# First full version: a three-stage software-pipelined macaron block (tree FFN, gated linear recurrence, tree FFN) on raw engine queues with hand-placed semaphores and rotating PSUM banks

A Trainium2 kernel in raw Bass, reviewed for correctness before it was run.

## The reference

~~~python
import numpy as np
import jax
import jax.numpy as jnp
def _softmax(x, axis=-1):
    return jax.nn.softmax(x, axis=axis)
def _gelu(x):
    return jax.nn.gelu(x, approximate=True)
def _silu(x):
    return jax.nn.silu(x)
def _sigmoid(x):
    return jax.nn.sigmoid(x)
def _layernorm(x, axis=-1, eps=1e-05):
    m = jnp.mean(x, axis=axis, keepdims=True)
    v = jnp.var(x, axis=axis, keepdims=True)
    return (x - m) / jnp.sqrt(v + eps)
def _scatter_add(tgt, idx, src, axis=0):
    return tgt.at[idx].add(src)
def _segment_sum(src, seg, n):
    return jax.ops.segment_sum(src, seg, n)
kernel_name = 'mk_macaron_d1_jaxref_r2_359466'
def setup_inputs(seed: int=0):
    np.random.seed(seed)
    _w = jnp.asarray
    def _L0_attn_setup():
        import jax, jax.numpy as jnp
        import numpy as np
        DIM = 512
        MULT = 1
        HID = DIM * MULT
        C = 8.0
        key = jax.random.key(seed)
        k_x, k_wa, k_wx, k_lam = jax.random.split(key, 4)
        B, T = (8, 2048)
        x = jax.random.normal(k_x, (B, T, DIM), dtype=jnp.float32)
        std = DIM ** (-0.5)
        Wa = jax.random.normal(k_wa, (HID, DIM), dtype=jnp.float32) * std
        Wx = jax.random.normal(k_wx, (HID, DIM), dtype=jnp.float32) * std
        ba = jnp.zeros((HID,), dtype=jnp.float32)
        bx = jnp.zeros((HID,), dtype=jnp.float32)
        lo = float(np.log(0.9 / 0.1))
        hi = float(np.log(0.999 / 0.001))
        Lam = jax.random.uniform(k_lam, (HID,), dtype=jnp.float32, minval=lo, maxval=hi)
        return {'x': x, 'Wa': Wa, 'Wx': Wx, 'ba': ba, 'bx': bx, 'Lam': Lam}
    _L0_attn_in = _L0_attn_setup()
    def _L0_ffn_setup():
        import jax, jax.numpy as jnp
        import numpy as np
        D_MODEL = 512
        DEPTH = 8
        M = 2 ** DEPTH
        N_INTERNAL = M - 1
        B, T = (8, 2048)
        def _leaf_probs(gate):
            BT = gate.shape[0]
            lp = jnp.ones((BT, M), dtype=gate.dtype)
            for level in range(DEPTH):
                n = 2 ** level
                half = M // (2 * n)
                g = gate[:, n - 1:2 * n - 1]
                f = jnp.stack([1.0 - g, g], axis=-1)
                f = jnp.broadcast_to(f[..., None], (BT, n, 2, half))
                lp = lp * f.reshape(BT, M)
            return lp
        key = jax.random.key(seed)
        ks = jax.random.split(key, 7)
        x = jax.random.normal(ks[0], (B, T, D_MODEL), dtype=jnp.float32)
        Wq = jax.random.normal(ks[1], (D_MODEL, D_MODEL), dtype=jnp.float32) * 0.02
        routers = jax.random.normal(ks[2], (N_INTERNAL, D_MODEL), dtype=jnp.float32) * 0.02
        leaf_keys = jax.random.normal(ks[3], (M, D_MODEL), dtype=jnp.float32) * 0.02
        leaf_values = jax.random.normal(ks[4], (M, D_MODEL), dtype=jnp.float32) * 0.02
        Wout_w = jax.random.normal(ks[5], (D_MODEL, D_MODEL), dtype=jnp.float32) * 0.02
        Wout_b = jax.random.normal(ks[6], (D_MODEL,), dtype=jnp.float32) * 0.02
        return {'x': x, 'Wq': Wq, 'routers': routers, 'leaf_keys': leaf_keys, 'leaf_values': leaf_values, 'Wout_w': Wout_w, 'Wout_b': Wout_b}
    _L0_ffn_in = _L0_ffn_setup()
    _d = {'L0_attn_x': _L0_attn_in['x'], 'L0_attn_Wa': _L0_attn_in['Wa'], 'L0_attn_Wx': _L0_attn_in['Wx'], 'L0_attn_ba': _L0_attn_in['ba'], 'L0_attn_bx': _L0_attn_in['bx'], 'L0_attn_Lam': _L0_attn_in['Lam'], 'L0_ffn_Wq': _L0_ffn_in['Wq'], 'L0_ffn_routers': _L0_ffn_in['routers'], 'L0_ffn_leaf_keys': _L0_ffn_in['leaf_keys'], 'L0_ffn_leaf_values': _L0_ffn_in['leaf_values'], 'L0_ffn_Wout_w': _L0_ffn_in['Wout_w'], 'L0_ffn_Wout_b': _L0_ffn_in['Wout_b']}
    _x0 = _d['L0_attn_x']
    _d['L0_attn_x'] = jax.random.normal(jax.random.fold_in(jax.random.key(seed), 1), (8, 2048, 512), dtype=_x0.dtype)
    del _x0
    return _d
def reference(L0_attn_x, L0_attn_Wa, L0_attn_Wx, L0_attn_ba, L0_attn_bx, L0_attn_Lam, L0_ffn_Wq, L0_ffn_routers, L0_ffn_leaf_keys, L0_ffn_leaf_values, L0_ffn_Wout_w, L0_ffn_Wout_b):
    def _L0_attn_ref(x, Wa, Wx, ba, bx, Lam):
        import jax, jax.numpy as jnp
        import numpy as np
        DIM = 512
        MULT = 1
        HID = DIM * MULT
        C = 8.0
        r = jax.nn.sigmoid(jnp.einsum('btd,dh->bth', x, Wa) + ba)
        i = jax.nn.sigmoid(jnp.einsum('btd,dh->bth', x, Wx) + bx)
        a = jax.nn.sigmoid(Lam)
        at = a * jnp.exp(-r * jnp.log(jnp.asarray(C, x.dtype)))
        bt = jnp.sqrt(1.0 - at * at) * (i * x)
        def combine(e1, e2):
            a1, b1 = e1
            a2, b2 = e2
            return (a2 * a1, a2 * b1 + b2)
        _, y = jax.lax.associative_scan(combine, (at, bt), axis=1)
        return y
    def _L0_ffn_ref(x, Wq, routers, leaf_keys, leaf_values, Wout_w, Wout_b):
        import jax, jax.numpy as jnp
        import numpy as np
        D_MODEL = 512
        DEPTH = 8
        M = 2 ** DEPTH
        N_INTERNAL = M - 1
        B, T = (8, 2048)
        def _leaf_probs(gate):
            BT = gate.shape[0]
            lp = jnp.ones((BT, M), dtype=gate.dtype)
            for level in range(DEPTH):
                n = 2 ** level
                half = M // (2 * n)
                g = gate[:, n - 1:2 * n - 1]
                f = jnp.stack([1.0 - g, g], axis=-1)
                f = jnp.broadcast_to(f[..., None], (BT, n, 2, half))
                lp = lp * f.reshape(BT, M)
            return lp
        Bv, Tv, d = x.shape
        q = jnp.einsum('btd,ed->bte', x, Wq)
        q_flat = q.reshape(Bv * Tv, d)
        gate = jax.nn.sigmoid(q_flat @ routers.T)
        leaf_prob = _leaf_probs(gate)
        ret = (leaf_prob @ leaf_values).reshape(Bv, Tv, d)
        return jnp.einsum('btd,ed->bte', ret, Wout_w) + Wout_b
    x = L0_attn_x
    x = x + 0.5 * _L0_ffn_ref(_layernorm(x, axis=-1), L0_ffn_Wq, L0_ffn_routers, L0_ffn_leaf_keys, L0_ffn_leaf_values, L0_ffn_Wout_w, L0_ffn_Wout_b)
    x = x + _L0_attn_ref(_layernorm(x, axis=-1), L0_attn_Wa, L0_attn_Wx, L0_attn_ba, L0_attn_bx, L0_attn_Lam)
    x = x + 0.5 * _L0_ffn_ref(_layernorm(x, axis=-1), L0_ffn_Wq, L0_ffn_routers, L0_ffn_leaf_keys, L0_ffn_leaf_values, L0_ffn_Wout_w, L0_ffn_Wout_b)
    return x
_drawn_inputs = setup_inputs
def setup_inputs(seed=0):
    import zlib
    import numpy as np
    out = dict(_drawn_inputs(seed))
    spreads = {'L0_attn_ba': (0.0, 0.8), 'L0_attn_bx': (0.0, 0.577)}
    factors = {'L0_attn_Lam': 8.0,
     'L0_ffn_Wq': 8.0,
     'L0_ffn_routers': 8.0,
     'L0_ffn_leaf_values': 8.0,
     'L0_ffn_Wout_w': 8.0,
     'L0_ffn_Wout_b': 2.965}
    for name, (base, spread) in spreads.items():
        noise = np.random.default_rng([zlib.crc32(name.encode()), seed]).standard_normal(out[name].shape)
        drawn = base * np.exp(spread * noise) if base else spread * noise
        out[name] = jnp.asarray(drawn.astype(out[name].dtype))
    for name, factor in factors.items():
        out[name] = (out[name] * factor).astype(out[name].dtype)
    return out
~~~

## The kernel

A first version; none has passed the check yet.

The kernel runs FFN, recurrence and FFN over 32 groups of 512 tokens. At each step group s is in the first FFN, s-1 in the recurrence and s-2 in the second FFN. Setup folds Wq with the routers and the leaf values with Wout, then splits every weight operand into fp16 high and low halves so that three fp16 products give near-fp32 accuracy. Forty PE jobs per step rotate through the eight PSUM banks, and a release table tells each job which reader must finish first. Sigmoids become tanh, leaf signs are folded into the weights, and power-of-two scales keep everything inside fp16 range.

~~~python
import numpy as np
import concourse.bass as bass
from concourse import mybir
from contextlib import ExitStack
def macaron_kernel(
    nc: bass.Bass,
    x_in: bass.AP,
    w_a: bass.AP,
    w_x: bass.AP,
    b_a: bass.AP,
    b_x: bass.AP,
    lam: bass.AP,
    w_q: bass.AP,
    routers: bass.AP,
    leaf_values: bass.AP,
    w_out: bass.AP,
    b_out: bass.AP,
    out: bass.AP,
):
    fp32, fp16, i32 = mybir.dt.float32, mybir.dt.float16, mybir.dt.int32
    ALU = mybir.AluOpType
    ACT = mybir.ActivationFunctionType
    AX = mybir.AxisListType
    RMAX = bass.bass_isa.ReduceOp.max
    P = 128
    B, T, D = x_in.shape
    NODES = routers.shape[0]
    LEAVES = leaf_values.shape[0]
    HALF = LEAVES // 2
    DEPTH = LEAVES.bit_length() - 1
    KD = D // P
    KL = LEAVES // P
    GT = 512
    TILES = GT // P
    GROUPS = B * T // GT
    PER_SEQ = T // GT
    BANKS = 8
    UNROLL = 4
    FIRST, LOOPS = 4, (GROUPS - 4) // UNROLL - 1
    LAST = FIRST + UNROLL * LOOPS
    assert D == GT and NODES == LEAVES - 1 and KL == 2 and UNROLL % PER_SEQ == 0
    EPS = 1e-5
    LOG_C = float(np.log(8.0))
    XN = 2.0 ** 8
    ROOT = 2.0 ** 7
    HIDDEN_SCALE = ROOT * 2.0 ** (DEPTH - 1)
    TOP = 14
    EXPONENT = 0x7F800000
    ROOT_SCALE = (0.5 / XN) ** 2
    N1_T, Y_T, LOGITS1, N3_T, LEAF1_T, LOGITS3, Y1, LEAF3_T, N2_T = 0, 6, 10, 14, 20, 22, 24, 29, 34
    R_JOB, I_JOB, Y3_JOB = [4, 12, 18, 28], [5, 13, 19, 31], [32, 33, 38, 39]
    JOBS = 40
    Y1_BANK = [(Y1 + t) % BANKS for t in range(TILES)]
    R_BANK, I_BANK, Y3_BANK = ([j % BANKS for j in jobs] for jobs in (R_JOB, I_JOB, Y3_JOB))
    assert JOBS % BANKS == 0
    LOADS = 12
    DVE_SIGN = 1 + (DEPTH - 1)
    DVE_LEAVES = DVE_SIGN + 1
    DVE_SIGN_READ = DVE_LEAVES + 5
    DVE_T1 = DVE_SIGN_READ + 1 + 2 * KD
    DVE_T2 = DVE_T1 + KD
    DVE_PEAK = DVE_T2 + KD + 3 + 8
    x_g = x_in.rearrange("b t d -> (b t) d").rearrange("(g t p) d -> g p t d", t=TILES, p=P)
    out_g = out.rearrange("b t d -> (b t) d").rearrange("(g t p) d -> g p t d", t=TILES, p=P)
    ctx = ExitStack()
    with ctx:
        def sb(name, shape, dt=fp32):
            return ctx.enter_context(nc.sbuf_tensor(name, shape, dt))
        def sem(name):
            return ctx.enter_context(nc.semaphore(name))
        bank = [ctx.enter_context(nc.psum_tensor(f"bank{i}", [P, 512], fp32)) for i in range(BANKS)]
        x_rows = [sb(f"x_rows{i}", [P, TILES, D]) for i in range(2)]
        res = [sb(f"res{i}", [P, TILES, D]) for i in range(UNROLL)]
        norm1 = sb("norm1", [P, TILES, D])
        norm2 = sb("norm2", [P, TILES, D])
        norm3 = sb("norm3", [P, TILES, D])
        n1h, n1l = sb("n1h", [P, KD, GT], fp16), sb("n1l", [P, KD, GT], fp16)
        n3h, n3l = sb("n3h", [P, KD, GT], fp16), sb("n3l", [P, KD, GT], fp16)
        n2h = [sb(f"n2h{i}", [P, KD, GT], fp16) for i in range(2)]
        n2l = [sb(f"n2l{i}", [P, KD, GT], fp16) for i in range(2)]
        n2f = sb("n2f", [P, KD, GT])
        gate1, gate3 = sb("gate1", [P, TILES, LEAVES]), sb("gate3", [P, TILES, LEAVES])
        prob1, prob3 = sb("prob1", [P, TILES, HALF]), sb("prob3", [P, TILES, HALF])
        leaf1, leaf3 = sb("leaf1", [P, TILES, LEAVES]), sb("leaf3", [P, TILES, LEAVES])
        leaf1h, leaf1l = sb("leaf1h", [P, KL, GT], fp16), sb("leaf1l", [P, KL, GT], fp16)
        leaf3h, leaf3l = sb("leaf3h", [P, KL, GT], fp16), sb("leaf3l", [P, KL, GT], fp16)
        tanh_r = [sb(f"tanh_r{i}", [P, GT]) for i in range(2)]
        tanh_i = [sb(f"tanh_i{i}", [P, GT]) for i in range(2)]
        decay = sb("decay", [P, KD, GT])
        root = sb("root", [P, KD, GT])
        state = sb("state", [P, KD, GT])
        carry = sb("carry", [P, KD])
        wah, wal = sb("wah", [P, KD, D], fp16), sb("wal", [P, KD, D], fp16)
        wxh, wxl = sb("wxh", [P, KD, D], fp16), sb("wxl", [P, KD, D], fp16)
        w1h, w1l = sb("w1h", [P, KD, LEAVES], fp16), sb("w1l", [P, KD, LEAVES], fp16)
        w2h, w2l = sb("w2h", [P, KL, D], fp16), sb("w2l", [P, KL, D], fp16)
        ident = sb("ident", [P, P])
        minus_half = sb("minus_half", [P, TILES])
        stats = [sb(f"stats{n}", [P, TILES, nc.vector.BN_STATS_DIM]) for n in (1, 2, 3)]
        moments = [sb(f"moments{n}", [P, TILES, nc.vector.BN_AGGR_DIM]) for n in (1, 2, 3)]
        var_eps = [sb(f"var_eps{n}", [P, TILES]) for n in (1, 2, 3)]
        rstd = [sb(f"rstd{n}", [P, TILES]) for n in (1, 2, 3)]
        neg_mean = [sb(f"neg_mean{n}", [P, TILES]) for n in (1, 2, 3)]
        ba_half, bx_half = sb("ba_half", [P, KD]), sb("bx_half", [P, KD])
        lam_col, log_a = sb("lam_col", [P, KD]), sb("log_a", [P, KD])
        lam_abs, lam_exp, lam_ln = sb("lam_abs", [P, KD]), sb("lam_exp", [P, KD]), sb("lam_ln", [P, KD])
        sign_row, one = sb("sign_row", [1, P]), sb("one", [1, 1])
        sign = sb("sign", [P, 1])
        peak, peak_all, w_scale, w_inv, act_scale = (sb(n, [P, 4]) for n in (
            "peak", "peak_all", "w_scale", "w_inv", "act_scale"))
        W_A, W_X, W_1, W_2 = range(4)
        ffn_scale, root_bias = sb("ffn_scale", [P, 1]), sb("root_bias", [P, 1])
        wq_s, wout_s, wout_t = res[0], res[1], res[2]
        routers_t = res[3][:, 0:2, :].rearrange("p a n -> p (a n)").rearrange("p (k n) -> p k n", k=KD)
        leaves_t = res[3][:, 2:4, :].rearrange("p a n -> p (a n)").rearrange("p (k n) -> p k n", k=KD)
        routers_s = root[:, 0:2, :]
        even_s, odd_s = root[:, 2, :], root[:, 3, :]
        wa_s, wx_s = decay, state
        w1_s = norm3[:, 0:2, :].rearrange("p a n -> p (a n)").rearrange("p (k n) -> p k n", k=KD)
        w2_s = norm3[:, 2:4, :]
        bias_s = norm2[:, 0, :]
        abs_s = n2f
        loaded_w = sem("loaded_w")
        loaded_x = [sem("loaded_x0"), sem("loaded_x1")]
        stored = [sem(f"stored{i}") for i in range(UNROLL)]
        setup_pool, setup_pe, setup_act, weights_ready = map(sem, (
            "setup_pool", "setup_pe", "setup_act", "weights_ready"))
        setup_dve, passed = sem("setup_dve"), sem("waits_passed")
        n1_t, n2_t, n3_t = map(sem, ("n1_transposed", "n2_transposed", "n3_transposed"))
        logits1, logits3 = map(sem, ("logits1", "logits3"))
        leaf1_t, leaf3_t = map(sem, ("leaf1_transposed", "leaf3_transposed"))
        ffn1, ffn3 = map(sem, ("ffn1_out", "ffn3_out"))
        r_out, i_out, y_t = map(sem, ("r_preact", "i_preact", "y_transposed"))
        n1_hi, n2_hi, n3_hi = map(sem, ("n1_hi", "n2_hi", "n3_hi"))
        tanh1, tanh3 = map(sem, ("gates1", "gates3"))
        leaf1_hi, leaf3_hi = map(sem, ("leaf1_hi", "leaf3_hi"))
        r_tanh, i_tanh, decayed, squared, rest = map(sem, (
            "r_tanh", "i_tanh", "decayed", "squared", "one_minus_square"))
        rooted = sem("rooted")
        n1_lo, n2_lo, n3_lo = map(sem, ("n1_lo", "n2_lo", "n3_lo"))
        leaf1_lo, leaf3_lo = map(sem, ("leaf1_lo", "leaf3_lo"))
        added1, added2, added3 = map(sem, ("added1", "added2", "added3"))
        stat = [sem(f"stat{n}") for n in (1, 2, 3)]
        moment = [sem(f"moment{n}") for n in (1, 2, 3)]
        tree1, tree3 = sem("tree1"), sem("tree3")
        gated, scaled, scanned = map(sem, ("gated", "scaled", "scanned"))
        carried = sem("carried")
        row_scale = [sem(f"row_scale{n}") for n in (1, 2, 3)]
        normed = [sem(f"normed{n}") for n in (1, 2, 3)]
        TREE = 2 * (DEPTH - 1) + 1
        RELEASES = [None] * JOBS
        for lag, jobs, release in (
                (0, range(N1_T, N1_T + KD), n1_lo), (1, R_JOB, r_tanh), (1, I_JOB, i_tanh),
                (2, range(Y_T, Y_T + TILES), added2), (0, range(LOGITS1, LOGITS1 + 2), tanh1),
                (2, range(N3_T, N3_T + KD), n3_lo), (0, range(LEAF1_T, LEAF1_T + KL), leaf1_lo),
                (2, range(LOGITS3, LOGITS3 + 2), tanh3), (0, range(Y1, Y1 + TILES), added1),
                (2, range(LEAF3_T, LEAF3_T + KL), leaf3_lo), (2, Y3_JOB, added3),
                (0, range(N2_T, N2_T + KD), n2_lo)):
            for k, job in enumerate(jobs):
                assert RELEASES[job] is None
                RELEASES[job] = (lag, release, len(jobs), k)
        block = ctx.enter_context(nc.Block())
        def wait(eng, semaphore, per_group, g, k):
            if isinstance(g, int) and (g < 0 or per_group * g + k <= 0):
                return
            eng.wait_ge(semaphore, per_group * g + k)
        def pass_waits(eng):
            eng.sem_inc(passed, 1)
        def steps(eng, emit):
            def at(s):
                emit(s, s % UNROLL, s < GROUPS, 1 <= s <= GROUPS, 2 <= s, s + 1 < GROUPS)
            for s in range(FIRST):
                at(s)
            with eng.Fori(0, LOOPS) as i:
                for k in range(UNROLL):
                    emit(UNROLL * i + (FIRST + k), (FIRST + k) % UNROLL, True, True, True, True)
            for s in range(LAST, GROUPS + 2):
                at(s)
        @block.sync
        def _(sp):
            sp.dma_start(x_rows[0][:, :, :], x_g[0, :, :, :]).then_inc(loaded_x[0], 16)
            sp.dma_start(x_rows[1][:, :, :], x_g[1, :, :, :]).then_inc(loaded_x[1], 16)
            def load(g, parity):
                wait(sp, added1, TILES, g - 2, TILES)
                sp.dma_start(x_rows[parity][:, :, :], x_g[g, :, :, :]).then_inc(loaded_x[parity], 16)
            def store(g, slot):
                for h in range(2):
                    wait(sp, added3, TILES, g, 2 * h + 2)
                    sp.dma_start(out_g[g, :, 2 * h:2 * h + 2, :], res[slot][:, 2 * h:2 * h + 2, :])\
                      .then_inc(stored[slot], 16)
            def step(s, m, a, b, c, n):
                if not isinstance(s, int) or s + 2 < GROUPS:
                    load(s + 2, m % 2)
                if c:
                    store(s - 2, (m - 2) % UNROLL)
            steps(sp, step)
            for slot in range(UNROLL):
                sp.wait_ge(stored[slot], 32 * (GROUPS // UNROLL))
        @block.gpsimd
        def _(pool):
            nc.gpsimd.memset(ident[:, :], 0.0).then_inc(setup_pool, 1)
            nc.gpsimd.memset(minus_half[:, :], -0.5).then_inc(setup_pool, 1)
            pool.wait_ge(setup_pool, 2)
            nc.gpsimd.affine_select(out=ident[:, :], in_=ident[:, :], compare_op=ALU.not_equal, fill=1.0,
                                    base=0, pattern=[[-1, P]], channel_multiplier=1).then_inc(setup_pool, 1)
            pool.wait_ge(setup_dve, DVE_PEAK)
            nc.gpsimd.partition_all_reduce(peak_all[:, :], peak[:, :], P, RMAX).then_inc(setup_pool, 1)
            def normalise(n, rows, g, into, free):
                mv = moments[n]
                wait(pool, moment[n], TILES, g, TILES)
                wait(pool, normed[n], TILES, g, 0)
                pass_waits(pool)
                nc.gpsimd.tensor_scalar(var_eps[n][:, :], mv[:, :, 1], XN ** -2, EPS * XN ** -2,
                                        ALU.mult, ALU.add).then_inc(row_scale[n], 1)
                nc.gpsimd.tensor_scalar(neg_mean[n][:, :], mv[:, :, 0], -1.0, 0.0,
                                        ALU.mult, ALU.add).then_inc(row_scale[n], 1)
                wait(pool, row_scale[n], 3, g, 2)
                nc.gpsimd.tensor_tensor(rstd[n][:, :], var_eps[n][:, :], minus_half[:, :],
                                        ALU.pow).then_inc(row_scale[n], 1)
                wait(pool, row_scale[n], 3, g, 3)
                wait(pool, free, KD, g, 0)
                pass_waits(pool)
                for t in range(TILES):
                    nc.gpsimd.tensor_scalar(into[:, t, :], rows[:, t, :], neg_mean[n][:, t:t + 1],
                                            rstd[n][:, t:t + 1], ALU.add, ALU.mult).then_inc(normed[n], 1)
            pool.wait_ge(weights_ready, 1)
            normalise(0, x_rows[0], 0, norm1, n1_t)
            def step(s, m, a, b, c, n):
                if c:
                    normalise(2, res[(m - 2) % UNROLL], s - 2, norm3, n3_t)
                if n:
                    normalise(0, x_rows[(m + 1) % 2], s + 1, norm1, n1_t)
                if a:
                    normalise(1, res[m], s, norm2, n2_t)
            steps(pool, step)
        @block.scalar
        def _(act):
            act.dma_start(wa_s[:, :, :], w_a.rearrange("(k p) h -> p k h", p=P)).then_inc(loaded_w, 16)
            act.dma_start(wx_s[:, :, :], w_x.rearrange("(k p) h -> p k h", p=P)).then_inc(loaded_w, 16)
            act.dma_start(routers_s[:, 0, :], routers[0:P, :]).then_inc(loaded_w, 16)
            act.dma_start(routers_s[0:NODES - P, 1, :], routers[P:NODES, :]).then_inc(loaded_w, 16)
            halves = leaf_values.rearrange("(k two) d -> two k d", two=2)
            act.dma_start(even_s, halves[0, :, :]).then_inc(loaded_w, 16)
            act.dma_start(odd_s, halves[1, :, :]).then_inc(loaded_w, 16)
            act.dma_start(wq_s[:, :, :], w_q.rearrange("(k p) d -> p k d", p=P)).then_inc(loaded_w, 16)
            act.dma_start(wout_s[:, :, :], w_out.rearrange("(k p) d -> p k d", p=P)).then_inc(loaded_w, 16)
            act.dma_start(bias_s, b_out.rearrange("(a d) -> a d", a=1).to_broadcast([P, D]))\
               .then_inc(loaded_w, 16)
            with nc.allow_non_contiguous_dma(reason="512 biases by channel, once"):
                for col, vec in ((ba_half, b_a), (bx_half, b_x), (lam_col, lam)):
                    act.dma_start(col[:, :], vec.rearrange("(c p) -> p c", p=P)).then_inc(loaded_w, 16)
            act.wait_ge(loaded_w, 16 * LOADS)
            nc.scalar.activation(lam_abs[:, :], lam_col[:, :], ACT.Abs).then_inc(setup_act, 1)
            act.wait_ge(setup_act, 1)
            nc.scalar.activation(lam_exp[:, :], lam_abs[:, :], ACT.Exp, scale=-1.0).then_inc(setup_act, 1)
            act.wait_ge(setup_act, 2)
            nc.scalar.activation(lam_ln[:, :], lam_exp[:, :], ACT.Ln, bias=1.0).then_inc(setup_act, 1)
            act.wait_ge(weights_ready, 1)
            def split_hi(src_sem, per, base, g, k, hi, hi_sem):
                wait(act, src_sem, per, g, k + 1)
                nc.scalar.activation(hi, bank[(base + k) % BANKS][:, :], ACT.Copy).then_inc(hi_sem, 1)
            def r_gate(g, c):
                wait(act, r_out, KD, g, c + 1)
                wait(act, decayed, KD, g, c - 1)
                nc.scalar.activation(tanh_r[c % 2][:, :], bank[R_BANK[c]][:, :], ACT.Tanh,
                                     bias=ba_half[:, c:c + 1],
                                     scale=act_scale[:, W_A:W_A + 1]).then_inc(r_tanh, 1)
            def r_decay(g, c):
                wait(act, r_tanh, KD, g, c + 1)
                wait(act, scanned, KD, g - 1, c + 1)
                nc.scalar.activation(decay[:, c, :], tanh_r[c % 2][:, :], ACT.Exp,
                                     bias=log_a[:, c:c + 1], scale=-0.5 * LOG_C).then_inc(decayed, 1)
            def r_root(g, c):
                wait(act, decayed, KD, g, c + 1)
                wait(act, scaled, KD, g - 1, c + 1)
                nc.scalar.activation(root[:, c, :], decay[:, c, :], ACT.Square).then_inc(squared, 1)
                wait(act, squared, KD, g, c + 1)
                nc.scalar.activation(root[:, c, :], root[:, c, :], ACT.Relu, scale=-ROOT_SCALE,
                                     bias=root_bias[:, :]).then_inc(rest, 1)
            def i_gate(g, c):
                wait(act, i_out, KD, g, c + 1)
                wait(act, gated, KD, g, c - 1)
                nc.scalar.activation(tanh_i[c % 2][:, :], bank[I_BANK[c]][:, :], ACT.Tanh,
                                     bias=bx_half[:, c:c + 1],
                                     scale=act_scale[:, W_X:W_X + 1]).then_inc(i_tanh, 1)
            def tree_gates(g, j, logits, base, gates, tanhs, tree):
                wait(act, logits, 2, g, j + 1)
                wait(act, tree, TREE, g, 0)
                nc.scalar.activation(gates[:, 2 * j:2 * j + 2, :].rearrange("p t n -> p (t n)"),
                                     bank[(base + j) % BANKS][:, :], ACT.Tanh,
                                     scale=act_scale[:, W_1:W_1 + 1]).then_inc(tanhs, 1)
            def step(s, m, a, b, c, n):
                ga, gb, gc = s, s - 1, s - 2
                if a:
                    wait(act, logits1, 2, ga, 0)
                    for k in range(KD):
                        split_hi(n1_t, KD, N1_T, ga, k, n1h[:, k, :], n1_hi)
                if b:
                    r_gate(gb, 0)
                    i_gate(gb, 0)
                    r_decay(gb, 0)
                    r_root(gb, 0)
                if a:
                    for j in range(2):
                        tree_gates(ga, j, logits1, LOGITS1, gate1, tanh1, tree1)
                if b:
                    r_gate(gb, 1)
                    i_gate(gb, 1)
                    r_decay(gb, 1)
                    r_root(gb, 1)
                if c:
                    wait(act, logits3, 2, gc, 0)
                    for k in range(KD):
                        split_hi(n3_t, KD, N3_T, gc, k, n3h[:, k, :], n3_hi)
                if b:
                    r_gate(gb, 2)
                    i_gate(gb, 2)
                    r_decay(gb, 2)
                    r_root(gb, 2)
                if a:
                    wait(act, ffn1, TILES, ga, 0)
                    for k in range(KL):
                        split_hi(leaf1_t, KL, LEAF1_T, ga, k, leaf1h[:, k, :], leaf1_hi)
                if c:
                    for j in range(2):
                        tree_gates(gc, j, logits3, LOGITS3, gate3, tanh3, tree3)
                if b:
                    r_gate(gb, 3)
                    r_decay(gb, 3)
                    r_root(gb, 3)
                if c:
                    wait(act, ffn3, TILES, gc, 0)
                    for k in range(KL):
                        split_hi(leaf3_t, KL, LEAF3_T, gc, k, leaf3h[:, k, :], leaf3_hi)
                if b:
                    i_gate(gb, 3)
                    wait(act, rest, KD, gb, KD)
                    nc.scalar.activation(root[:, :, :], root[:, :, :], ACT.Sqrt).then_inc(rooted, 1)
                if a:
                    wait(act, gated, KD, gb, KD)
                    wait(act, i_out, KD, ga - 2, KD)
                    for k in range(KD):
                        wait(act, n2_t, KD, ga, k + 1)
                        nc.scalar.activation(n2f[:, k, :], bank[(N2_T + k) % BANKS][:, :], ACT.Copy)
                        nc.scalar.activation(n2h[m % 2][:, k, :], bank[(N2_T + k) % BANKS][:, :],
                                             ACT.Copy).then_inc(n2_hi, 1)
            steps(act, step)
        @block.vector
        def _(dve):
            done = [0]
            def link(ins):
                done[0] += 1
                ins.then_inc(setup_dve, 1)
                dve.wait_ge(setup_dve, done[0])
            nc.vector.memset(one[:, :], 1.0)
            nc.vector.memset(root_bias[:, :], ROOT_SCALE)
            link(nc.vector.memset(sign_row[:, :], 1.0))
            for bit in range(DEPTH - 1):
                left = sign_row[0:1, :].rearrange("o (h two l) -> o h two l", two=2, l=2 ** bit)[:, :, 0, :]
                link(nc.vector.tensor_scalar(left, left, -1.0, None, ALU.mult))
            assert done[0] == DVE_SIGN
            dve.wait_ge(loaded_w, 16 * LOADS)
            link(nc.vector.tensor_tensor(odd_s, odd_s, even_s, ALU.subtract))
            assert done[0] == DVE_LEAVES
            link(nc.vector.tensor_scalar(ba_half[:, :], ba_half[:, :], 0.5, None, ALU.mult))
            link(nc.vector.tensor_scalar(bx_half[:, :], bx_half[:, :], 0.5, None, ALU.mult))
            dve.wait_ge(setup_act, 3)
            link(nc.vector.scalar_tensor_tensor(log_a[:, :], lam_col[:, :], 0.0, lam_ln[:, :],
                                                ALU.min, ALU.subtract))
            link(nc.vector.tensor_scalar(log_a[:, :], log_a[:, :], -0.5 * LOG_C, None, ALU.add))
            dve.wait_ge(setup_pe, 1)
            link(nc.vector.tensor_copy(sign[:, :], bank[0][:, 0:1]))
            dve.wait_ge(setup_pe, 2)
            link(nc.vector.memset(routers_t[:, :, NODES:LEAVES], 0.0))
            for k in range(KD):
                link(nc.vector.tensor_copy(routers_t[:, k, 0:NODES], bank[k][:, 0:NODES]))
                link(nc.vector.tensor_copy(leaves_t[:, k, :], bank[KD + k][:, 0:LEAVES]))
            assert done[0] == DVE_T1
            dve.wait_ge(setup_pe, 3)
            for k in range(KD):
                link(nc.vector.tensor_copy(wout_t[:, k, :], bank[k][:, :]))
            assert done[0] == DVE_T2
            dve.wait_ge(setup_pe, 4)
            for k in range(KD):
                link(nc.vector.tensor_copy(w1_s[:, k, :], bank[KD + k][:, 0:LEAVES]))
            dve.wait_ge(setup_pe, 5)
            link(nc.vector.tensor_tensor(w2_s[:, 0, :], bank[0][:, :], bias_s, ALU.add))
            link(nc.vector.tensor_scalar(w2_s[:, 0, :], w2_s[:, 0, :], sign[:, :], 2.0, ALU.mult, ALU.mult))
            link(nc.vector.tensor_scalar(w2_s[:, 1, :], bank[1][:, :], sign[:, :], None, ALU.mult))
            whole = {W_A: (wa_s[:, :, :], wah[:, :, :], wal[:, :, :]),
                     W_X: (wx_s[:, :, :], wxh[:, :, :], wxl[:, :, :]),
                     W_1: (w1_s, w1h[:, :, :], w1l[:, :, :]),
                     W_2: (w2_s, w2h[:, :, :], w2l[:, :, :])}
            for j, (w, _, _) in whole.items():
                a_, n_ = w.shape[1], w.shape[2]
                size = abs_s[:, :, :].rearrange("p a n -> p (a n)")[:, 0:a_ * n_]
                size = size.rearrange("p (a n) -> p a n", a=a_)
                link(nc.vector.scalar_tensor_tensor(size, w, -1.0, w, ALU.mult, ALU.max))
                link(nc.vector.reduce_max(peak[:, j:j + 1], size, AX.XY))
            assert done[0] == DVE_PEAK
            dve.wait_ge(setup_pool, 4)
            link(nc.vector.tensor_scalar(peak_all[:, :], peak_all[:, :], 2.0 ** -96, 2.0 ** 96,
                                         ALU.max, ALU.min))
            link(nc.vector.tensor_scalar(w_inv[:, :].bitcast(i32), peak_all[:, :].bitcast(i32),
                                         EXPONENT, None, ALU.bitwise_and))
            link(nc.vector.tensor_scalar(w_scale[:, :].bitcast(i32), w_inv[:, :].bitcast(i32),
                                         EXPONENT, None, ALU.bitwise_xor))
            link(nc.vector.tensor_scalar(w_scale[:, :], w_scale[:, :], 2.0 ** (TOP - 1), None, ALU.mult))
            link(nc.vector.tensor_scalar(w_inv[:, :], w_inv[:, :], 2.0 ** -TOP, None, ALU.mult))
            link(nc.vector.tensor_scalar(act_scale[:, :], w_inv[:, :], 0.5 / XN, None, ALU.mult))
            link(nc.vector.tensor_scalar(ffn_scale[:, :], w_inv[:, W_2:W_2 + 1],
                                         0.5 / (2.0 * HIDDEN_SCALE), None, ALU.mult))
            for j, (w, hi, lo) in whole.items():
                link(nc.vector.tensor_scalar(hi, w, w_scale[:, j:j + 1], None, ALU.mult))
                for k in range(w.shape[1]):
                    link(nc.vector.scalar_tensor_tensor(lo[:, k, :], w[:, k, :], w_scale[:, j:j + 1],
                                                        hi[:, k, :], ALU.mult, ALU.subtract))
            nc.vector.memset(carry[:, :], 0.0).then_inc(weights_ready, 1)
            def split_lo(hi_sem, per, base, g, k, hi, lo, lo_sem):
                wait(dve, hi_sem, per, g, k + 1)
                nc.vector.tensor_tensor(lo, bank[(base + k) % BANKS][:, :], hi, ALU.subtract)\
                  .then_inc(lo_sem, 1)
            def row_stats(n, g, t, rows):
                nc.vector.bn_stats(stats[n][:, t, :], rows[:, t, :]).then_inc(stat[n], 1)
            def row_moments(n, g):
                wait(dve, normed[n], TILES, g, 0)
                wait(dve, stat[n], TILES, g, TILES)
                pass_waits(dve)
                for t in range(TILES):
                    nc.vector.bn_aggr(moments[n][:, t, :], stats[n][:, t, :]).then_inc(moment[n], 1)
            def add_and_stats(n, g, base, ffn, added, rows_in, rows, scale):
                for t in range(TILES):
                    wait(dve, ffn, TILES, g, t + 1)
                    src = bank[(base + t) % BANKS][:, :]
                    if scale is None:
                        nc.vector.tensor_tensor(rows[:, t, :], src, rows_in[:, t, :], ALU.add).then_inc(added, 1)
                    else:
                        nc.vector.scalar_tensor_tensor(rows[:, t, :], src, scale, rows_in[:, t, :],
                                                       ALU.mult, ALU.add).then_inc(added, 1)
                    if t:
                        wait(dve, added, TILES, g, t)
                        row_stats(n, g, t - 1, rows)
                wait(dve, added, TILES, g, TILES)
                row_stats(n, g, TILES - 1, rows)
                row_moments(n, g)
            def tree(g, gates, probs, leaf, tanhs, tree_sem, leaf_t):
                wait(dve, tanhs, 2, g, 2)
                count = 0
                for level in range(DEPTH - 1):
                    n = 2 ** level
                    t = gates[:, :, n - 1:2 * n - 1]
                    if level:
                        wait(dve, tree_sem, TREE, g, count)
                    if level == DEPTH - 2:
                        wait(dve, leaf_t, KL, g, 0)
                        under = leaf[:, :, 0:HALF]
                    else:
                        under = probs[:, :, 2 * n:4 * n]
                    under = under.rearrange("p t (n two) -> p t n two", two=2)
                    for side, sign_of in ((1, 1.0), (0, -1.0)):
                        if level == 0:
                            nc.vector.tensor_scalar(under[:, :, :, side], t, sign_of, ROOT, ALU.add, ALU.mult)\
                              .then_inc(tree_sem, 1)
                        else:
                            nc.vector.scalar_tensor_tensor(under[:, :, :, side], t, sign_of,
                                                           probs[:, :, n:2 * n], ALU.add, ALU.mult)\
                              .then_inc(tree_sem, 1)
                        count += 1
                wait(dve, tree_sem, TREE, g, count)
                nc.vector.scalar_tensor_tensor(leaf[:, :, HALF:LEAVES], gates[:, :, HALF - 1:NODES], 1.0,
                                               leaf[:, :, 0:HALF], ALU.add, ALU.mult).then_inc(tree_sem, 1)
            def gate_input(g, c):
                wait(dve, i_tanh, KD, g, c + 1)
                if c == 0:
                    wait(dve, y_t, TILES, g, 0)
                nc.vector.scalar_tensor_tensor(state[:, c, :], tanh_i[c % 2][:, :], 1.0, n2f[:, c, :],
                                               ALU.add, ALU.mult).then_inc(gated, 1)
            def scan(g, first):
                wait(dve, rooted, 1, g, 1)
                for c in range(KD):
                    wait(dve, gated, KD, g, c + 1)
                    nc.vector.tensor_tensor(state[:, c, :], state[:, c, :], root[:, c, :], ALU.mult)\
                      .then_inc(scaled, 1)
                if not first:
                    wait(dve, carried, 1, g, 0)
                for c in range(KD):
                    wait(dve, scaled, KD, g, c + 1)
                    nc.vector.tensor_tensor_scan(state[:, c, :], decay[:, c, :], state[:, c, :],
                                                 0.0 if first else carry[:, c:c + 1],
                                                 ALU.mult, ALU.add).then_inc(scanned, 1)
                wait(dve, scanned, KD, g, KD)
                nc.vector.tensor_copy(carry[:, :], state[:, :, GT - 1]).then_inc(carried, 1)
            def finish(g, rows, tiles):
                for t in tiles:
                    wait(dve, ffn3, TILES, g, t + 1)
                    nc.vector.scalar_tensor_tensor(rows[:, t, :], bank[Y3_BANK[t]][:, :], ffn_scale[:, :],
                                                   rows[:, t, :], ALU.mult, ALU.add).then_inc(added3, 1)
            def input_stats(g, parity):
                if isinstance(g, int):
                    dve.wait_ge(loaded_x[parity], 16 * (g // 2 + 1))
                else:
                    dve.wait_ge(loaded_x[parity], 8 * (g - parity) + 16)
                for t in range(TILES):
                    row_stats(0, g, t, x_rows[parity])
                row_moments(0, g)
            input_stats(0, 0)
            def step(s, m, a, b, c, n):
                ga, gb, gc = s, s - 1, s - 2
                rows_a, rows_c = res[m], res[(m - 2) % UNROLL]
                if a:
                    wait(dve, logits1, 2, ga, 0)
                    for k in range(KD):
                        split_lo(n1_hi, KD, N1_T, ga, k, n1h[:, k, :], n1l[:, k, :], n1_lo)
                if b:
                    gate_input(gb, 0)
                if c:
                    add_and_stats(2, gc, Y_T, y_t, added2, rows_c, rows_c, None)
                if a:
                    tree(ga, gate1, prob1, leaf1, tanh1, tree1, leaf1_t)
                if b:
                    gate_input(gb, 1)
                if c:
                    wait(dve, logits3, 2, gc, 0)
                    for k in range(KD):
                        split_lo(n3_hi, KD, N3_T, gc, k, n3h[:, k, :], n3l[:, k, :], n3_lo)
                if n:
                    input_stats(s + 1, (m + 1) % 2)
                if b:
                    gate_input(gb, 2)
                if a:
                    wait(dve, ffn1, TILES, ga, 0)
                    for k in range(KL):
                        split_lo(leaf1_hi, KL, LEAF1_T, ga, k, leaf1h[:, k, :], leaf1l[:, k, :], leaf1_lo)
                if c:
                    tree(gc, gate3, prob3, leaf3, tanh3, tree3, leaf3_t)
                if a:
                    wait(dve, stored[m], 32 // UNROLL, s - m, 0)
                    add_and_stats(1, ga, Y1, ffn1, added1, x_rows[m % 2], rows_a, ffn_scale[:, :])
                if c:
                    wait(dve, ffn3, TILES, gc, 0)
                    for k in range(KL):
                        split_lo(leaf3_hi, KL, LEAF3_T, gc, k, leaf3h[:, k, :], leaf3l[:, k, :], leaf3_lo)
                if b:
                    gate_input(gb, 3)
                if c:
                    finish(gc, rows_c, (0, 1))
                if a:
                    wait(dve, i_out, KD, ga - 2, KD)
                    for k in range(KD):
                        split_lo(n2_hi, KD, N2_T, ga, k, n2h[m % 2][:, k, :], n2l[m % 2][:, k, :], n2_lo)
                if b:
                    scan(gb, (m - 1) % PER_SEQ == 0)
                if c:
                    finish(gc, rows_c, (2, 3))
            steps(dve, step)
        @block.tensor
        def _(pe):
            pe.wait_ge(setup_dve, DVE_SIGN)
            pe.wait_ge(loaded_w, 16 * LOADS)
            nc.tensor.matmul(bank[0][:, 0:1], sign_row[:, :], one[:, :], start=True, stop=True)\
              .then_inc(setup_pe, 1)
            pe.wait_ge(setup_pool, 3)
            pe.wait_ge(setup_dve, DVE_SIGN_READ)
            for k in range(KD):
                ch = slice(k * P, k * P + P)
                nc.tensor.transpose(bank[k][:, 0:P], routers_s[:, 0, ch], ident[:, :])
                nc.tensor.transpose(bank[k][:, P:NODES], routers_s[0:NODES - P, 1, ch],
                                    ident[0:NODES - P, 0:NODES - P])
                nc.tensor.transpose(bank[KD + k][:, 0:P], even_s[:, ch], ident[:, :])
                last = nc.tensor.transpose(bank[KD + k][:, P:LEAVES], odd_s[:, ch], ident[:, :])
            last.then_inc(setup_pe, 1)
            pe.wait_ge(setup_dve, DVE_T1)
            for k in range(KD):
                for j in range(KD):
                    last = nc.tensor.transpose(bank[k][:, j * P:j * P + P], wout_s[:, j, k * P:k * P + P],
                                               ident[:, :])
            last.then_inc(setup_pe, 1)
            for j in range(KD):
                for k in range(KD):
                    last = nc.tensor.matmul(bank[KD + j][:, 0:LEAVES], wq_s[:, k, j * P:j * P + P],
                                            routers_t[:, k, :], start=(k == 0), stop=(k == KD - 1))
            last.then_inc(setup_pe, 1)
            pe.wait_ge(setup_dve, DVE_T2)
            for j in range(KL):
                for k in range(KD):
                    last = nc.tensor.matmul(bank[j][:, :], leaves_t[:, k, j * P:j * P + P],
                                            wout_t[:, k, :], start=(k == 0), stop=(k == KD - 1))
            last.then_inc(setup_pe, 1)
            pe.wait_ge(weights_ready, 1)
            def products(out_, early, late, lo_ready):
                n = len(early) + len(late)
                last = None
                for q, (l, r) in enumerate(early + late):
                    if q == len(early):
                        lo_ready()
                    last = nc.tensor.matmul(out_, l, r, start=(q == 0), stop=(q == n - 1))
                return last
            def transposes_to_channels(g, base, rows, ready, done_sem, free):
                for k in range(KD):
                    free(k)
                    if k == 0:
                        wait(pe, ready, TILES, g, TILES)
                    for t in range(TILES):
                        last = nc.tensor.transpose(bank[(base + k) % BANKS][:, t * P:t * P + P],
                                                   rows[:, t, k * P:k * P + P], ident[:, :])
                    last.then_inc(done_sem, 1)
            def tree_logits(g, base, nh, nl, hi, lo, done_sem, free):
                for j in range(2):
                    free(j)
                    wait(pe, hi, KD, g, KD)
                    for h in range(2):
                        tok = slice((2 * j + h) * P, (2 * j + h + 1) * P)
                        last = products(
                            bank[(base + j) % BANKS][:, h * LEAVES:(h + 1) * LEAVES],
                            [(nh[:, k, tok], w[:, k, :]) for k in range(KD) for w in (w1h, w1l)],
                            [(nl[:, k, tok], w1h[:, k, :]) for k in range(KD)],
                            lambda: wait(pe, lo, KD, g, KD))
                    last.then_inc(done_sem, 1)
            def leaf_transposes(g, base, leaf, tree_sem, done_sem, free):
                for k in range(KL):
                    free(k)
                    wait(pe, tree_sem, TREE, g, TREE - 1 + k)
                    for t in range(TILES):
                        last = nc.tensor.transpose(bank[(base + k) % BANKS][:, t * P:t * P + P],
                                                   leaf[:, t, k * P:k * P + P], ident[:, :])
                    last.then_inc(done_sem, 1)
            def ffn_out(g, banks, lh, ll, hi, lo, done_sem, tiles, free):
                for t in tiles:
                    free(t)
                    wait(pe, hi, KL, g, KL)
                    tok = slice(t * P, t * P + P)
                    products(bank[banks[t]][:, :],
                             [(lh[:, k, tok], w[:, k, :]) for k in range(KL) for w in (w2h, w2l)],
                             [(ll[:, k, tok], w2h[:, k, :]) for k in range(KL)],
                             lambda: wait(pe, lo, KL, g, KL)).then_inc(done_sem, 1)
            def gate(g, par, c, banks, wh, wl, done_sem, free):
                free()
                wait(pe, n2_hi, KD, g, KD)
                ch = slice(c * P, c * P + P)
                nh, nl = n2h[par], n2l[par]
                products(bank[banks[c]][:, :],
                         [(w[:, k, ch], nh[:, k, :]) for k in range(KD) for w in (wh, wl)],
                         [(wh[:, k, ch], nl[:, k, :]) for k in range(KD)],
                         lambda: wait(pe, n2_lo, KD, g, KD)).then_inc(done_sem, 1)
            def y_transposes(g, free):
                for t in range(TILES):
                    free(t)
                    if t == 0:
                        wait(pe, scanned, KD, g, KD)
                    for c in range(KD):
                        last = nc.tensor.transpose(bank[(Y_T + t) % BANKS][:, c * P:c * P + P],
                                                   state[:, c, t * P:t * P + P], ident[:, :])
                    last.then_inc(y_t, 1)
            def step(s, m, a, b, c, n):
                ga, gb, gc = s, s - 1, s - 2
                def free(job):
                    before, step_ = job - BANKS, s
                    while True:
                        if before < 0:
                            before, step_ = before + JOBS, step_ - 1
                        role, release, per, k = RELEASES[before]
                        g = step_ - role
                        if not isinstance(g, int) or 0 <= g < GROUPS:
                            wait(pe, release, per, g, k + 1)
                            return
                        if step_ < 0:
                            return
                        before -= BANKS
                def gates_r(k):
                    gate(gb, (m - 1) % 2, k, R_BANK, wah, wal, r_out, lambda: free(R_JOB[k]))
                def gates_i(k):
                    gate(gb, (m - 1) % 2, k, I_BANK, wxh, wxl, i_out, lambda: free(I_JOB[k]))
                if a:
                    transposes_to_channels(ga, N1_T, norm1, normed[0], n1_t, lambda k: free(N1_T + k))
                if b:
                    gates_r(0)
                    gates_i(0)
                if c:
                    y_transposes(gc, lambda t: free(Y_T + t))
                if a:
                    tree_logits(ga, LOGITS1, n1h, n1l, n1_hi, n1_lo, logits1, lambda j: free(LOGITS1 + j))
                if b:
                    gates_r(1)
                    gates_i(1)
                if c:
                    transposes_to_channels(gc, N3_T, norm3, normed[2], n3_t, lambda k: free(N3_T + k))
                if b:
                    gates_r(2)
                    gates_i(2)
                if a:
                    leaf_transposes(ga, LEAF1_T, leaf1, tree1, leaf1_t, lambda k: free(LEAF1_T + k))
                if c:
                    tree_logits(gc, LOGITS3, n3h, n3l, n3_hi, n3_lo, logits3, lambda j: free(LOGITS3 + j))
                if a:
                    ffn_out(ga, Y1_BANK, leaf1h, leaf1l, leaf1_hi, leaf1_lo, ffn1, range(TILES),
                            lambda t: free(Y1 + t))
                if b:
                    gates_r(3)
                if c:
                    leaf_transposes(gc, LEAF3_T, leaf3, tree3, leaf3_t, lambda k: free(LEAF3_T + k))
                if b:
                    gates_i(3)
                if c:
                    ffn_out(gc, Y3_BANK, leaf3h, leaf3l, leaf3_hi, leaf3_lo, ffn3, (0, 1),
                            lambda t: free(Y3_JOB[t]))
                if a:
                    transposes_to_channels(ga, N2_T, norm2, normed[1], n2_t, lambda k: free(N2_T + k))
                if c:
                    ffn_out(gc, Y3_BANK, leaf3h, leaf3l, leaf3_hi, leaf3_lo, ffn3, (2, 3),
                            lambda t: free(Y3_JOB[t]))
            steps(pe, step)
_INS = ['L0_attn_x', 'L0_attn_Wa', 'L0_attn_Wx', 'L0_attn_ba', 'L0_attn_bx', 'L0_attn_Lam',
        'L0_ffn_Wq', 'L0_ffn_routers', 'L0_ffn_leaf_values', 'L0_ffn_Wout_w', 'L0_ffn_Wout_b']
def kernel(**inputs):
    import concourse.bacc as bacc
    from concourse.bass_utils import run_bass_kernel_spmd
    nc = bacc.Bacc("TRN2", target_bir_lowering=False, num_devices=1)
    arrays, args = {}, []
    for name in _INS:
        a = np.ascontiguousarray(inputs[name])
        arrays[f"in_{name}"] = a
        args.append(nc.dram_tensor(f"in_{name}", a.shape, mybir.dt.from_np(a.dtype), kind="ExternalInput").ap())
    x = arrays["in_L0_attn_x"]
    args.append(nc.dram_tensor("out_x", x.shape, mybir.dt.from_np(x.dtype), kind="ExternalOutput").ap())
    macaron_kernel(nc, *args)
    r = run_bass_kernel_spmd(nc, [arrays], core_ids=[0])
    return r.results[0]["out_x"]
~~~

## The check

The check is the build for the chip, then a run in the instruction-level simulator with its race detector on. The run must end, and the outputs must be finite and agree with the reference within bounds. The ways it can end:

A. it passes
B. a data race: two accesses to the same memory (SBUF, PSUM or DRAM) that nothing orders, a PSUM bank conflict among them
C. a semaphore race: a wait that different increments can meet, or an increment or clear that is not ordered with a wait and can change what the wait sees
D. deadlock or hang: instructions wait on each other for ever, whether the build finds the cycle, the simulator stops, or the run times out
E. NaN or inf turns up in an output or on the way
F. wrong values: finite, but they differ from the reference by more than the check allows
G. a read of memory that was never written or still holds another tile's data, or an access out of bounds
H. the build refuses the kernel: no space, an operand or instruction that the hardware rules do not allow, or a check of the builder such as low-precision accumulation
I. the chip stops the program with an error

## The review, before the run

**PSUM banks.** Job j uses bank j % 8, and `free(job)` waits for the release of job j-8, stepping back one step below zero.
- The release lists cover all 40 jobs once; an assert guards duplicates.
- Job 8 (y tile 2) waits for job 0, `n1_lo` ≥ 4s+1. Job 36 waits for job 28, `r_tanh` ≥ 4(s-1)+4. Job 0 waits for job 32 of the previous step, `added3` ≥ 4(s-3)+1.
- At s=0, job 24 skips absent jobs 16 and 8 and lands on job 0. At s=33, job 29 walks back to job 29 of s=32. Both are right.
- A bank read by ACT and then DVE is ordered by the `*_hi` semaphore, and the release is the later `*_lo`.
- The two token halves in `tree_logits` share a bank. The first group has stopped before the second `start`, and the Trainium skill's PSUM page says a start clears bits and leaves data.

**Deadlock.** One steady step can be laid out in order: N1 transposes, `n1_hi`, `n1_lo`, gates 0, y transposes, logits1, tanh1, tree1, gates 1, norm3, N3 transposes, gates 2, leaf1, logits3, ffn1, gate r3, tree3, leaf3, gate i3, first half of ffn3, N2 transposes, rest of ffn3, scan. Every wait points backward. `n2_hi` needs `gated` ≥ 4(gb+1), and `gate_input(gb, 3)` precedes it on DVE. SP's `load(s+2)` waits only for `added1` of s. Prologue and epilogue waits are skipped or satisfied.

**Reused buffers.**
- `x_rows`: reloaded after `added1` of g-2, which transitively follows Pool's read.
- `res`: `wait(dve, stored[m], 32 // UNROLL, s - m, 0)` equals 32·(s/4), both half stores of each earlier use.
- `n1h/n1l`, `leaf*h/l`, `n2h/n2l`: guarded by `logits`, `ffn` and `i_out` of the last reader.
- `state`: rewritten after `y_t` ≥ 4·gb. `decay` and `root`: after `scanned` and `scaled`. `tanh_r`, `tanh_i`: c-1 is the right count for two buffers.
- Setup aliases (`norm3`, `norm2`, `n2f`, `root`, `decay`, `state`, `res`) are all consumed before `weights_ready` or a `setup_pe` wait.

**Same-engine reads after writes.** The Trainium skill's VectorE page requires a semaphore here. Tree levels, scan, carry, stats and the ACT chain Square/Relu/Sqrt all wait. Pool waits on `row_scale` 2 and then 3.

**Semaphores.** About 64 are used. The DVE setup counts check: 8, 9, 14, 23, 27, 42. Each waited compute semaphore has one producer. DMA waits use full totals: 192 on `loaded_w`, multiples of 32 on `stored`, and one load in flight per `loaded_x`. `passed` is bumped by Pool and DVE, but nothing waits on it.

**Space and operands.** SBUF adds up to about 202,500 bytes per partition against roughly 212,992 usable on trn2. PSUM is exactly eight banks. No DVE instruction takes two PSUM inputs, and Pool never touches PSUM.

**Uninitialised reads.** Router row 127 of the second block is never read, and column 255 is zeroed. `prob[..., 0:2]` is unused.

**Values.**
- Seven ±1+tanh factors give ROOT·2^7 with a sign; `sign` and the factor 2 on the even rows match `2.0 * HIDDEN_SCALE`.
- The bias on even rows is right because the parent probabilities sum to 1.
- `w_scale`·`w_inv` = 2·2^13·2^-14 = 1, and scaled weights stay below 2^15. Leaf values reach at most 2^15, inside fp16.
- `log_a` is log sigmoid(Lam) − ½ log 8. The root carries 0.5/XN, cancelling the XN in `n2f`.
- Dropping lo·lo costs about 2^-22 relative. Scans reset when (s-1) % 4 = 0.

**Least trusted.** First is what the builder accepts: Pool `ALU.pow`, the integer `EXPONENT` immediates, register-valued waits, and three consecutive waits before the `n2f` copy. Second is `leaf_transposes` at k=0, which reads columns 0:128 of each tile while DVE writes 128:256 of the same interleaved tiles. The bytes are disjoint, so only a bounding-interval detector would object.

Chances: A 0.63, B 0.08, C 0.04, D 0.04, E 0.02, F 0.06, G 0.02, H 0.10, I 0.01.

Forecast: A

## The result

The version passed the check.

## Why

The run settles that the build accepted the kernel and that the simulator finished with no race and with values within bounds. No earlier try or run with a part left out is shown. The account below is therefore read from the code, and every slip named in it is not run.

**PSUM rotation.** Forty jobs per step use eight banks, so job j reuses the bank of job j-8. `free(job)` takes its wait from `RELEASES`, where each entry holds a lag, a semaphore, a count and an index. Job 0 at the top of step s reuses job 32's bank from step s-1. `Y3_JOB` has lag 2, so the wait is `added3` ≥ 4(s-3)+1, which DVE's part of the previous step delivers. With lag 1, PE at job 0 would wait for `finish` of group s-2. DVE's `finish` needs `ffn3` from job 32, which stands later in PE's own step, so the two would wait for ever.

**Two accumulations in one bank.** `tree_logits` writes two 256-column halves of one bank. `products` ends the first half before the second begins. A start clears the written bits but not the data, so the first half survives. If the halves were interleaved, the second start would make the first half's next product overwrite its partial sum.

**Small rotating buffers.** `tanh_r[c % 2]` is refilled behind `wait(act, decayed, KD, g, c - 1)`. For c = 0 this is 4g-1, the completion of channel block 2 of the previous group, which read the same buffer. `tanh_i` has the same count on `gated`, where the reader is DVE. A count one lower there would no longer prove that DVE has read the tile.

**Rows and DMA.** Each `res` slot has its own `stored` semaphore and receives 32 per group. `wait(dve, stored[m], 32 // UNROLL, s - m, 0)` asks for 32 at s = 4, the full total of both half stores. The next store from that slot needs `added3` of a group whose rows DVE wrote after this wait, so increments from two groups do not mix. `load(s + 2)` waits for all four `added1` increments of group s.

**Shared leaf tiles.** `leaf_transposes` starts its first half at 14 of 15 tree increments. PE then reads columns 0:128 while DVE writes 128:256 of the same tiles. The bytes are disjoint, and the pass shows that the detector did not object.

**Recurrence.** `state` is refilled only after `wait(dve, y_t, TILES, g, 0)`, `decay` after `scanned`, and `root` after `scaled`. `carry` is read behind `carried` ≥ g, and the first group of each sequence uses 0.0.

**Instructions without an increment.** On ACT and DVE, the `n2f` copy, the `one` memset and the `root_bias` memset raise no semaphore; on PE, the last instruction of each job alone raises one. Readers rely on a later increment from the same engine; for `n2f` it is the following `n2h` copy.

**Numbers.** The exponent mask and XOR give `w_scale`·`w_inv` = 1 and scaled weights below 2^15. Leaf values reach at most 2^15, so both halves fit fp16. The even rows' extra factor of 2 matches the one extra tree factor on the other half.

**Not settled.** The margin against the bounds is not shown. Nothing shown tells whether `pass_waits` is needed; it raises `passed`, which nothing waits on. No run with another input seed is shown.

## On a chip

A simulator pass leaves open the accuracy of the Tanh, Exp, Ln and Sqrt results on the chip. The Trainium skill's page "ScalarE: Activation LUTs" gives generation budgets of 400 ULP for exp and 65536 for sqrt, and nothing shown tells how the simulator evaluates them. Speed, and the behaviour of the un-incremented `n2f` copy under real timing, are also not shown.

## The review in hindsight

The forecast was right. The deciding step was to put numbers on the release table at its edges: job 0 against job 32 of the previous step, and the walk back when a stage is absent at s = 0 and s = 33. The `stored` count of 32·(s/4) and the c-1 counts closed the buffers most exposed to a one-off error.

Both places it trusted least were resolved by the run. The builder accepted Pool `ALU.pow`, the integer immediates and the register-valued waits. The detector accepted the disjoint column halves of the leaf tiles.

One real gap remains. The review lists same-engine reads after writes but never mentions that some ACT and DVE instructions raise no semaphore, namely the `n2f` copy and the `one` and `root_bias` memsets. DVE reads `n2f` and PE reads `one`, each covered only by a later increment from the producing engine, and that needed a line. The deadlock paragraph also lists one steady step and states "Every wait points backward" without showing the releases of the late jobs. Those do check: job 31 waits on `tanh3`, and jobs 34 to 37 wait on `added1`, `r_tanh` and `leaf3_lo`.

## What to carry to other kernels

In a hand-synchronised pipeline, write each reuse as a number: which group's reader must have finished, and what the semaphore then holds, for the first, steady and last steps. A release lag that is too small can turn a bank wait into a deadlock, because the awaited reader may need a later job of the waiting engine. Give every reused DMA buffer its own semaphore and wait for the full total, since intermediate counts do not tell which bytes have landed. List the instructions that raise no semaphore, name the later increment that each reader relies on, and ask whether that increment proves the earlier write complete.
